# A change to a kernel

A Trainium2 kernel in raw Bass for eight cores. Each change is traced through the code before it is run; then its result is given, and at the end why.

## The inputs

From the reference program:

~~~python
kernel_name = 'mk_conv_preact_d4_conv_nchw1024_r4_341577'
~~~

The reference program's inputs, by name, type and shape, before any split over the cores:

~~~text
x: float32 [16, 256, 32, 32]
L0_conv_W: float32 [8, 32, 288]
L0_conv_b: float32 [8, 32]
L1_conv_weight: float32 [256, 256]
L1_conv_bias: float32 [256, 1]
L2_conv_w_qkv: float32 [768, 256]
L2_conv_w_lin: float32 [256, 256, 1, 1]
L2_conv_b_lin: float32 [256]
L3_conv_w_qkv: float32 [768, 256]
L3_conv_w_lin: float32 [256, 256, 1, 1]
L3_conv_b_lin: float32 [256]
~~~

## The kernel

This version passes the check below. Parts that the changes do not touch are left out, as marked.

~~~python
from collections import namedtuple
from contextlib import ExitStack
import concourse.bass as bass
import numpy as np
from concourse import mybir
F32 = mybir.dt.float32
ALU = mybir.AluOpType
ACT = mybir.ActivationFunctionType
AX = mybir.AxisListType
CORES = 8
P = 128
ALL_B, C, HH, WW = 16, 256, 32, 32
B = ALL_B // CORES
N = HH * WW
CH = C // P
GN_EPS = 1e-5
CG = 32
GH = P // CG
K = 3
TAPS = K * K
PADW = WW + K - 1
ROWS = 16
PART = ROWS + K - 1
PIECES = CH * 2
HEADS, D = 16, 16
I = D // 2
TOK4 = N // C
SCALE = D ** -0.5
BANK = 512
U = C // P
Q, KEY = 0, 1
SQ = 32
TB = P // SQ
S = SQ // TB
TL = 2
TH = SQ // TL
A, Bs = 0, 1
EVENTS = [("conv0", 0), ("conv0", 1), ("conv1", 0), ("conv1", 1), (A, 0), (A, 1)]
EV = {e: i for i, e in enumerate(EVENTS)}
Tile = namedtuple("Tile", "layer batch j t")
TILES = [Tile(layer, b, j, (layer * B + b) * TOK4 + j) for layer in (A, Bs) for b in range(B) for j in range(TOK4)]
LAST = len(TILES) - 1
ZEROS = 6
def tile(t):
# ... lines 45 to 57 stand in the diff
            return ctx.enter_context(nc.sbuf_tensor(name, shape, F32))
# ... lines 59 to 65 stand in the diff
        w0_sb = sb("w0_sb", [P, PIECES, TAPS + 1, CG])
        ones = sb("ones", [P, BANK])
        w1_sb = sb("w1_sb", [P, CH, C])
        wq_sb = sb("wq_sb", [P, 2, CH, 3 * C])
# ... lines 70 to 93 stand in the diff
        RA, RB, E = ([[sb(f"{n}{w}{i}", [P, U, C]) for i in range(2)] for w in (Q, KEY)] for n in ("RA", "RB", "E"))
        peak, total, rtotal = (sb(n, [P, 2, 2, U, HEADS]) for n in ("peak", "total", "rtotal"))
        KZ = [sb(f"KZ{i}", [P, D, U + 1, HEADS]) for i in range(2)]
        QZ = [sb(f"QZ{i}", [P, HEADS, U + 1, D]) for i in range(2)]
        KT = [sb(f"KT{i}", [P, TH, U * D, TL]) for i in range(2)]
        QT = [sb(f"QT{i}", [P, TH, U * HEADS, TL]) for i in range(2)]
        VT = [sb(f"VT{i}", [P, TH, D, TL]) for i in range(2)]
        o_sb = [sb(f"o_sb{i}", [P, D, U, HEADS]) for i in range(2)]
        lin_sb = [sb(f"lin_sb{i}", [P, CH, C]) for i in range(2)]
        V4 = sb("V4", [P, TB, TH, D, TL])
# ... lines 104 to 129 stand in the diff
        vt_done, v4_done = sem("vt_done"), sem("v4_done")
        add_done = (sem("addq_done"), sem("addk_done"))
        peak_done = (sem("peakq_done"), sem("peakk_done"))
        sub_done = (sem("subq_done"), sem("subk_done"))
        exp_done = (sem("expq_done"), sem("expk_done"))
        sum_done = (sem("sumq_done"), sem("sumk_done"))
        rsum_done = (sem("rsumq_done"), sem("rsumk_done"))
        div_done = (sem("divq_done"), sem("divk_done"))
        kt_done, qt_done = sem("kt_done"), sem("qt_done")
        ctx_sum, ctx_done, o_sum, o_done = sem("ctx_sum"), sem("ctx_done"), sem("o_sum"), sem("o_done")
        lin_done, w_done, out_done, last_out = sem("lin_done"), sem("w_done"), sem("out_done"), sem("last_out")
        stored = [sem(f"stored{i}") for i in range(2)]
        block = ctx.enter_context(nc.Block())
        def bn_count(e):
            return sum(CH * (TOK4 if kind == A else 2) for kind, _ in EVENTS[:e + 1])
        @block.sync
        def _(sp):
            def load_x(b):
                for m in range(CH):
                    sp.dma_start(X[:, b, m, :], x[b, m * P:(m + 1) * P, :]).then_inc(x_loaded[b][m], 16)
            def load_pieces(b):
# ... lines 151 to 157 stand in the diff
            sp.dma_start(w1_sb[:], w1).then_inc(w1_loaded, 16)
            sp.dma_start(b1_sb[:], b1).then_inc(w1_loaded, 16)
            load_x(1)
            sp.dma_start(wq_sb[:, A], wq[:, A]).then_inc(attn_loaded[A], 16)
            sp.dma_start(rope_sb[:], rope).then_inc(attn_loaded[A], 16)
            sp.dma_start(wl_sb[:, A], wl[:, A]).then_inc(attn_loaded[A], 16)
            sp.dma_start(bl_sb[:], bl).then_inc(attn_loaded[A], 16)
            sp.dma_start(wq_sb[:, Bs], wq[:, Bs]).then_inc(attn_loaded[Bs], 16)
            sp.dma_start(wl_sb[:, Bs], wl[:, Bs]).then_inc(attn_loaded[Bs], 16)
            for t in TILES[:LAST]:
                if t.layer == Bs:
                    sp.wait_ge(out_done, t.t + 1)
                    sp.dma_start(y[t.batch, :, t.j * C:(t.j + 1) * C].rearrange("(m p) n -> p m n", p=P),
                                 lin_sb[t.t % 2][:]).then_inc(stored[t.t % 2], 16)
            t = TILES[LAST]
            for m in range(CH):
                sp.wait_ge(last_out, m + 1)
                sp.dma_start(y[t.batch, m * P:(m + 1) * P, t.j * C:(t.j + 1) * C], lin_sb[LAST % 2][:, m, :]
                             ).then_inc(stored[LAST % 2], 16)
            for i in range(2):
# ... lines 178 to 203 stand in the diff
                        for g in range(GH):
# ... lines 205 to 259 stand in the diff
            def q(t):
                pe.wait_ge(xn_dve, t.t // TOK4 + 1)
                bank_free(t, rot_done[Q])
                for u in range(U):
                    for k in range(CH):
                        last = pe.matmul(q_bank[t.t][:, u * C:(u + 1) * C],
                                         XQ[t.batch][:, k, t.j * C + u * P:t.j * C + (u + 1) * P],
                                         wq_sb[:, t.layer, k, 0:C], start=k == 0, stop=k == CH - 1)
                last.then_inc(q_done, 1)
            def kv(t):
                pe.wait_ge(xn_act, t.t // TOK4 + 1)
                bank_free(t, rot_done[KEY], vt_done)
                for u in range(U):
                    for k in range(CH):
                        last = pe.matmul(kv_pair[t.t][:, u * BANK:(u + 1) * BANK],
                                         XN[t.batch][:, k, t.j * C + u * P:t.j * C + (u + 1) * P],
                                         wq_sb[:, t.layer, k, C:3 * C], start=k == 0, stop=k == CH - 1)
                last.then_inc(kv_done, 1)
            def context(t):
# ... lines 279 to 282 left out
                for s in range(S):
                    for cg in range(TB):
                        tok = s * TB + cg
                        out = CT[cg * SQ:(cg + 1) * SQ, s * TB * D:(s + 1) * TB * D].rearrange("p (b e) -> p b e", b=TB)
                        last = pe.matmul(out, KT[t.t % 2][:, tok // TL, :, tok % TL], V4[:, :, tok // TL, :, tok % TL],
                                         start=True, stop=True, tile_position=(0, cg * SQ))
                last.then_inc(ctx_sum, 1)
            def attend(t):
# ... lines 291 to 297 left out
                for s in range(S):
                    for tb in range(TB):
                        tok = tb * S + s
                        out = OT[tb * SQ:(tb + 1) * SQ, s * TB * D:(s + 1) * TB * D].rearrange("p (b e) -> p b e", b=TB)
                        last = pe.matmul(out, QT[t.t % 2][:, tok // TL, :, tok % TL], C4[:, :, tok // TL, :, tok % TL],
                                         start=True, stop=True, tile_position=(0, tb * SQ))
                last.then_inc(o_sum, 1)
            def linear(t):
# ... lines 306 to 308 left out
                for m in range(CH):
                    for u in range(U):
                        last = pe.matmul(W[:, m * C:(m + 1) * C], wl_sb[:, t.layer, u, m * P:(m + 1) * P],
                                         o_sb[t.t % 2][:, :, u, :], start=u == 0, stop=u == U - 1)
                last.then_inc(lin_done, 1)
            pe.wait_ge(attn_loaded[A], 16 * 4)
# ... lines 315 to 356 stand in the diff
        @block.scalar
        def _(act):
            def normalize_pieces(b):
                act.wait_ge(x_norm_ready, b + 1)
# ... lines 361 to 368 stand in the diff
                act.wait_ge(norm_ready, EV["conv0", b] + 1)
                for m in range(CH):
                    normalize(EV["conv0", b], b, XN[b][:, m, :], X[:, b, m, :], m).then_inc(xn1_done, 1)
            for b in range(B):
                normalize_pieces(b)
            for b in range(B):
                pointwise_input(b)
            def attention_input(layer, b):
                if layer == A:
                    act.wait_ge(l1_done, b * 4 + 4)
                    e = EV["conv1", b]
                else:
                    act.wait_ge(kv_done, (b + 1) * TOK4)
                    e = EV[A, b]
                act.wait_ge(norm_ready, e + 1)
                for m in range(CH):
                    last = normalize(e, b, XN[b][:, m, :].rearrange("p (j c) -> p j c", j=TOK4),
                                     X[:, b, m, :].rearrange("p (c j) -> p j c", j=TOK4), m)
                last.then_inc(xn_act, 1)
# ... lines 388 to 390 left out
            def spread_v(t, squares):
# ... lines 392 to 395 left out
                for tb in squares:
                    rows = slice(tb * SQ, (tb + 1) * SQ)
                    last = act.activation(V4[rows, tb], VT[t.t % 2][rows], ACT.Copy)
                if squares[-1] == TB - 1:
                    last.then_inc(v4_done, 1)
            def spread_context(t):
# ... lines 402 to 404 left out
                for cg in range(TB):
                    rows = slice(cg * SQ, (cg + 1) * SQ)
                    last = act.activation(C4[rows, cg].rearrange("p a e b -> p a b e"),
                                          CT[rows, :].rearrange("p (s b e) -> p b s e", s=S, b=TB),
                                          ACT.Copy, scale=SCALE)
                last.then_inc(ctx_done, 1)
            def leave_linear(t):
                if t.t >= 2:
                    act.wait_ge(out_done, t.t - 1)
                if t.t >= B * TOK4 + 2:
                    act.wait_ge(stored[t.t % 2], 16 * ((t.t - B * TOK4) // 2))
                act.wait_ge(lin_done, t.t + 1)
                for m in range(CH):
                    last = act.activation(lin_sb[t.t % 2][:, m, :], W[:, m * C:(m + 1) * C], ACT.Identity,
                                          bias=bl_sb[:, t.layer, m:m + 1])
                last.then_inc(w_done, 1)
# ... lines 421 to 427 left out
            act.wait_ge(zeros_done, ZEROS)
            act.wait_ge(attn_loaded[A], 16 * 4)
            soften(TILES[0])
            exp(TILES[1], KEY)
            for t in TILES:
                n1, p, new = tile(t.t + 1), tile(t.t - 1), input_at(t)
                spread_context(t)
                if new and new[0] == Bs:
                    attention_input(*new)
                if n1:
                    soften(n1)
                if new and new[0] == A:
                    attention_input(*new)
                if p:
# ... lines 442 to 516 stand in the diff
                dve.tensor_tensor(X[:, b, m, :], X[:, b, m, :], TS[:, m, :], ALU.add).then_inc(res_done, 1)
            def conv0_stats(b, m):
                if b or m:
                    dve.wait_ge(res_pool, b * CH + m)
                else:
# ... lines 522 to 544 stand in the diff
            conv0_stats(0, 0)
            conv0_stats(0, 1)
            gn(EV["conv0", 0])
            for m in range(CH):
                trade(1, m)
            def attention_input(layer, b):
                if layer == Bs:
                    dve.wait_ge(q_done, (b + 1) * TOK4)
                e = EV["conv1" if layer == A else A, b]
                dve.wait_ge(norm_ready, e + 1)
                for m in range(CH):
                    for u in range(U):
                        last = dve.tensor_scalar(
# ... lines 558 to 560 left out
                last.then_inc(xn_dve, 1)
            def rotate(t, w):
# ... lines 563 to 574 left out
                dve.wait_ge(q_done if w == Q else kv_done, t.t + 1)
                dve.tensor_tensor(ra, src, cos, ALU.mult)
                dve.tensor_tensor(rb[x0], src[x1], sin[x0], ALU.mult)
                dve.tensor_tensor(rb[x1], src[x0], sin[x1], ALU.mult).then_inc(rot_done[w], 1)
            def softmax_axis(a, w):
                return a[:].rearrange("p u (m n) -> p u m n", n=D)
            def peaks(t, w):
                dve.wait_ge(add_done[w], t.t + 1)
                dve.tensor_reduce(peak[:, t.t % 2, w], softmax_axis(RA[w][t.t % 2], w), AX.X, ALU.max).then_inc(peak_done[w], 1)
            def sums(t, w):
                dve.wait_ge(exp_done[w], t.t + 1)
                dve.tensor_reduce(total[:, t.t % 2, w], softmax_axis(E[w][t.t % 2], w), AX.X, ALU.add).then_inc(sum_done[w], 1)
# ... lines 587 to 593 left out
            def transpose_k(t):
                if t.t >= 2:
                    dve.wait_ge(ctx_sum, t.t - 1)
                dve.wait_ge(div_done[KEY], t.t + 1)
                for u in range(U):
                    last = dve.transpose(KT[t.t % 2][:, :, u * D:(u + 1) * D, :].rearrange("p a d b -> p d a b"),
                                         KZ[t.t % 2][:, :, u:u + 2, :])
                last.then_inc(kt_done, 1)
            def transpose_q(t):
                if t.t >= 2:
                    dve.wait_ge(o_sum, t.t - 1)
                dve.wait_ge(div_done[Q], t.t + 1)
                for u in range(U):
                    last = dve.transpose(QT[t.t % 2][:, :, u * HEADS:(u + 1) * HEADS, :].rearrange("p a h b -> p h a b"),
                                         QZ[t.t % 2][:, :, u:u + 2, :])
                last.then_inc(qt_done, 1)
            def transpose_o(t):
                if t.t >= 2:
                    dve.wait_ge(lin_done, t.t - 1)
                dve.wait_ge(o_sum, t.t + 1)
                dve.transpose(o_sb[t.t % 2][:].rearrange("p e u h -> p e (u h)"),
                              OT.rearrange("p (t e) -> p e t", e=D)).then_inc(o_done, 1)
            def statistics(t):
                dve.wait_ge(out_done, t.t + 1)
                for m in range(CH):
# ... lines 619 to 660 stand in the diff
                        rotate(n1, Q)
# ... lines 662 to 669 stand in the diff
                if t.t == 0:
                    rotate(third, KEY)
                if n1:
                    if t.t:
                        peaks(n1, Q)
                    sums(n1, KEY)
                if t.t == 0:
                    rotate(third, Q)
                    transpose_v(third)
                transpose_o(t)
                if n1:
# ... lines 681 to 690 stand in the diff
            for m in range(CH):
                dve.scalar_tensor_tensor(out=lin_sb[LAST % 2][:, m, :], in0=W[:, m * C:(m + 1) * C],
                                         scalar=bl_sb[:, t.layer, m:m + 1],
                                         in1=X[:, t.batch, m, t.j * C:(t.j + 1) * C],
                                         op0=ALU.add, op1=ALU.add).then_inc(last_out, 1)
        @block.gpsimd
# ... lines 697 to 715 stand in the diff
                pool.tensor_tensor(X[:, b, m, :], X[:, b, m, :], TS[:, m, :], ALU.add).then_inc(res_pool, 1)
            pool.wait_ge(half_done, 1)
            for b in range(B):
                x_gn(b)
            add_traded(0, 1)
            gn(EV["conv0", 0])
            for m in range(CH):
                add_traded(1, m)
            pool.wait_ge(zeros_done, ZEROS)
# ... lines 725 to 727 left out
            def rows(a):
# ... lines 729 to 731 left out
            def add(t, w):
                pool.wait_ge(rot_done[w], t.t + 1)
                ra = RA[w][t.t % 2][:]
                pool.tensor_tensor(ra, ra, RB[w][t.t % 2][:], ALU.add).then_inc(add_done[w], 1)
            def sub(t, w):
                pool.wait_ge(peak_done[w], t.t + 1)
                ra = rows(RA[w][t.t % 2][:])
                pool.tensor_tensor(ra, ra, spread(peak, t, w), ALU.subtract).then_inc(sub_done[w], 1)
            def divide(t, w):
                pool.wait_ge(rsum_done[w], t.t + 1)
                if t.t >= 2:
                    pool.wait_ge(qt_done if w == Q else kt_done, t.t - 1)
                i = t.t % 2
                out = (QZ if w == Q else KZ)[i][:, :, 0:U + 1:2, :].rearrange("p m u n -> p u m n")
                pool.tensor_tensor(out, rows(E[w][i][:]), spread(rtotal, t, w), ALU.mult).then_inc(div_done[w], 1)
            def residual(t):
                pool.wait_ge(w_done, t.t + 1)
                now = X[:, t.batch, :, t.j * C:(t.j + 1) * C]
                new = now if t.layer == A else lin_sb[t.t % 2][:]
                pool.tensor_tensor(new, lin_sb[t.t % 2][:], now, ALU.add).then_inc(out_done, 1)
            def each(stage, t):
                for w in (KEY, Q):
                    stage(t, w)
            first, second = TILES[0:2]
            for stage, t in ((add, first), (sub, first), (add, second)):
                each(stage, t)
            for w in (KEY, Q):
                divide(first, w)
# ... lines 760 to 776 stand in the diff
    import concourse.bacc as bacc
    from concourse.bass_utils import run_bass_kernel_spmd
    def halves(v):
        v = np.asarray(v)
        v = v.reshape(CH, P, -1).transpose(1, 0, 2)
        return np.ascontiguousarray(v[:, :, 0] if v.shape[2] == 1 else v)
    def qkv(w):
        q, k, v = np.asarray(w).reshape(HEADS, 3, D, C).transpose(1, 0, 2, 3)
        return halves(np.concatenate([a.reshape(C, C) for a in (q, k.transpose(1, 0, 2), v.transpose(1, 0, 2))]).T)
    def layers(of, *vs):
        return np.ascontiguousarray(np.stack([of(v) for v in vs], axis=1))
    tokens = np.arange(N, dtype=np.float32).reshape(U, P, TOK4).transpose(1, 2, 0)
    tokens = np.stack([tokens.reshape(SQ, TB, TOK4, U).transpose(1, 0, 2, 3).reshape(P, TOK4, U), tokens], axis=1)
    freq = (np.float32(1) / np.float32(10000) ** (np.arange(0, D, 2, dtype=np.float32) / np.float32(D))).astype(np.float32)
# ... lines 791 to 798 stand in the diff
    bias = np.zeros((CH, GH, CG, 1, CG), np.float32)
    bias[:, :, 0, 0, :] = np.asarray(L0_conv_b).reshape(CH, GH, CG)
    w0 = np.concatenate([w0, bias], axis=3)
    w0 = turned([w0[q // 2] for q in range(PIECES)])
    def pieces(image):
        image = np.pad(image, ((0, 0), (1, 1), (1, 1))).reshape(CH, GH, CG, PADW, PADW)
        rows = [image[q // 2, :, :, q % 2 * ROWS:q % 2 * ROWS + PART] for q in range(PIECES)]
        return turned(rows).reshape(P, PIECES, PART * PADW)
    shared = {
        "w0": np.ascontiguousarray(w0),
        "w1": halves(np.asarray(L1_conv_weight).T), "b1": halves(np.asarray(L1_conv_bias).reshape(C)),
# ... lines 810 to 816 stand in the diff
             "x": np.ascontiguousarray(images[core].reshape(B, C, N)), **shared} for core in range(CORES)]
    nc = bacc.Bacc("TRN2", target_bir_lowering=False, num_devices=1)
    args = [nc.dram_tensor(n, a.shape, mybir.dt.from_np(a.dtype), kind="ExternalInput").ap() for n, a in maps[0].items()]
    y = nc.dram_tensor("y", (B, C, N), F32, kind="ExternalOutput").ap()
    build(nc, *args, y)
    r = run_bass_kernel_spmd(nc, maps, core_ids=list(range(CORES)))
    return np.concatenate([r.results[core]["y"] for core in range(CORES)]).reshape(ALL_B, C, HH, WW)
~~~

## The check

Each version is built for the chip and then run in the instruction-level simulator with its race detector on. The run must end, and the outputs must be finite and agree with the reference within bounds. A version can fail by a data race, a semaphore race, a deadlock, NaN or inf, wrong values, a read of memory that it has not written, or a refusal by the build. The simulator fills memory that was never written with NaN and refuses most reads of bytes that still belong to an earlier tile.

## Change 1, to the kernel above

~~~diff
--- before.py
+++ after.py
@@ -45,13 +45,10 @@
     return TILES[t] if 0 <= t <= LAST else None
 def ends(t):
     return t and t.layer == A and t.j == TOK4 - 1
-def norm_at(t):
-    p3 = tile(t.t - 3)
-    return EV[A, p3.batch] if ends(p3) else None
 def input_at(t):
     p3 = tile(t.t - 3)
     return (A, 1) if t.t == 1 else (Bs, p3.batch) if ends(p3) else None
-def build(nc, xr, x, w0, w1, b1, wq, wl, bl, rope, group_in, y):
+def build(nc, xr, x, w0, w1, b1, wq, wl, bl, rope, y):
     ctx = ExitStack()
     with ctx:
         def sb(name, shape):
@@ -59,7 +56,6 @@
         def sem(name):
             return ctx.enter_context(nc.semaphore(name))
         X = sb("X", [P, B, CH, N])
-        group = sb("group", [P, 3, P])
         rope_sb = sb("rope_sb", [P, 2, TOK4, U, 2, D])
         b1_sb = sb("b1_sb", [P, CH])
         bl_sb = sb("bl_sb", [P, 2, CH])
@@ -70,24 +66,21 @@
         wl_sb = sb("wl_sb", [P, 2, CH, C])
         ne = len(EVENTS)
         bn6 = sb("bn6", [P, ne, CH, TOK4, 6])
-        mv = sb("mv", [P, ne, CH, 2])
-        gn_means = sb("gn_means", [P, ne, CH])
-        gn_d = sb("gn_d", [P, ne, CH])
-        gn_dd = sb("gn_dd", [P, ne, CH])
-        gn_dv = sb("gn_dv", [P, ne, CH])
-        gn_nm = sb("gn_nm", [P, ne, CH])
-        gn_ve = sb("gn_ve", [P, ne, CH])
-        mhalf = sb("mhalf", [P, CH])
-        norm = sb("norm", [P, ne, 2, CH])
+        stats = sb("stats", [P, ne, 2, SQ])
+        folded = sb("folded", [P, ne, 3, SQ])
+        group_mv = sb("group_mv", [P, ne, 2, TB])
+        group_ve = sb("group_ve", [P, ne, TB])
+        mhalf = sb("mhalf", [P, TB])
+        group_norm = sb("group_norm", [P, ne, 2, TB])
+        norm = sb("norm", [P, ne, 2, SQ])
         XR = [sb(f"XR{b}", [P, PIECES, PART, PADW]) for b in range(B)]
         x_bn6 = sb("x_bn6", [P, B, PIECES, 6])
-        x_mv = sb("x_mv", [P, B, PIECES, 2])
-        x_rhs = sb("x_rhs", [P, B, 2, 2, CH])
-        x_d = sb("x_d", [P, B, 2, CH])
-        x_dd = sb("x_dd", [P, B, 2, CH])
-        x_nm = sb("x_nm", [P, B, 2, CH])
-        x_ve = sb("x_ve", [P, B, 2, CH])
-        x_norm = sb("x_norm", [P, B, 2, 2, CH])
+        x_stats = sb("x_stats", [P, B, 2, 2, SQ])
+        x_folded = sb("x_folded", [P, B, 2, 3, SQ])
+        x_group_mv = sb("x_group_mv", [P, B, 2, TB])
+        x_group_ve = sb("x_group_ve", [P, B, TB])
+        x_group_norm = sb("x_group_norm", [P, B, 2, TB])
+        x_norm = sb("x_norm", [P, B, 2, 2, SQ])
         TS = sb("TS", [P, CH, N])
         XN = [sb(f"XN{b}", [P, CH, N]) for b in range(B)]
         XQ = [sb("XQ0", [P, CH, N])[:], TS[:]]
@@ -104,26 +97,26 @@
         C4 = sb("C4", [P, TB, TH, D, TL])
         pairs = [ctx.enter_context(nc.psum_tensor(f"pair{i}", [P, U * BANK], F32)) for i in range(4)]
         banks = [pair[:, c * BANK:(c + 1) * BANK] for pair in pairs for c in range(2)]
-        CV = pairs[0:CH]
-        QB, CT, OT, W, GN = banks[2:7]
-        kv_pair = [pairs[2 if t.t == 1 else 0] for t in TILES]
-        q_bank = [banks[7] if t.t == 1 else QB for t in TILES]
-        L1 = [OT, W, banks[7], CT]
+        CV = [pairs[b * CH:(b + 1) * CH] for b in range(B)]
+        L1 = [banks[b * 4:(b + 1) * 4] for b in range(B)]
+        QB, CT, OT, W = banks[2:6]
+        SPARE = banks[7]
+        kv_pair = [pairs[3 if t.t == 1 else 0] for t in TILES]
+        q_bank = [OT if t.t == 1 else QB for t in TILES]
         KV = [pair[:].rearrange("p (u w n) -> p u w n", u=U, w=2) for pair in kv_pair]
-        XGN = GN[:, 2 * ne * CH:2 * ne * CH + B * 2 * PIECES].rearrange("p (b k c m) -> p b k c m", b=B, k=2, c=2)
         xr_loaded = [[sem(f"xr_loaded{b}{q}") for q in range(PIECES)] for b in range(B)]
         x_loaded = [[sem(f"x_loaded{b}{m}") for m in range(CH)] for b in range(B)]
-        group_loaded, w0_loaded, w1_loaded = sem("group_loaded"), sem("w0_loaded"), sem("w1_loaded")
+        w0_loaded, w1_loaded = sem("w0_loaded"), sem("w1_loaded")
         attn_loaded = [sem(f"attn_loaded{layer}") for layer in (A, Bs)]
-        half_done, ones_done, zeros_done = sem("half_done"), sem("ones_done"), sem("zeros_done")
-        x_bn_done, x_aggr_done, x_gn_rhs, x_gn_sum = sem("x_bn_done"), sem("x_aggr_done"), sem("x_gn_rhs"), sem("x_gn_sum")
-        x_gn_diff, x_gn_sq, x_gn_var, x_gn_rstd = sem("x_gn_diff"), sem("x_gn_sq"), sem("x_gn_var"), sem("x_gn_rstd")
+        ones_done, half_done, counts_done, zeros_done = sem("ones_done"), sem("half_done"), sem("counts_done"), sem("zeros_done")
+        x_bn_done, x_aggr_done, x_fold_done, x_mv_done = sem("x_bn_done"), sem("x_aggr_done"), sem("x_fold_done"), sem("x_mv_done")
+        x_ve_done, x_rstd_done, x_shift_done = sem("x_ve_done"), sem("x_rstd_done"), sem("x_shift_done")
         x_norm_ready, x_normed_act, x_normed_dve = sem("x_norm_ready"), sem("x_normed_act"), sem("x_normed_dve")
         conv_done = sem("conv_done")
         ts_done = [sem(f"ts_done{m}") for m in range(CH)]
         res_done, res_pool = sem("res_done"), sem("res_pool")
-        bn_done, aggr_done, gn_rhs, gn_sum = sem("bn_done"), sem("aggr_done"), sem("gn_rhs"), sem("gn_sum")
-        gn_diff, gn_sq, gn_var, gn_rstd, norm_ready = sem("gn_diff"), sem("gn_sq"), sem("gn_var"), sem("gn_rstd"), sem("norm_ready")
+        bn_done, aggr_done, fold_done, mv_done = sem("bn_done"), sem("aggr_done"), sem("fold_done"), sem("mv_done")
+        ve_done, rstd_done, shift_done, norm_ready = sem("ve_done"), sem("rstd_done"), sem("shift_done"), sem("norm_ready")
         xn1_done, l1_done, l1_sum = sem("xn1_done"), sem("l1_done"), sem("l1_sum")
         xn_act, xn_dve, kv_done, q_done = sem("xn_act"), sem("xn_dve"), sem("kv_done"), sem("q_done")
         rot_done = (sem("rotq_done"), sem("rotk_done"))
@@ -151,7 +144,6 @@
                 for q in range(PIECES):
                     sp.dma_start(XR[b][:, q].rearrange("p r c -> p (r c)"), xr[b, :, q, :]).then_inc(xr_loaded[b][q], 16)
             load_pieces(0)
-            sp.dma_start(group[:], group_in).then_inc(group_loaded, 16)
             sp.dma_start(w0_sb[:], w0).then_inc(w0_loaded, 16)
             load_pieces(1)
             load_x(0)
@@ -178,26 +170,11 @@
                 sp.wait_ge(stored[i], 16 * (B * TOK4 // 2 + (CH - 1) * (i == LAST % 2)))
         @block.tensor
         def _(pe):
-            def gn(e, k):
-                pe.wait_ge(gn_rhs, 2 * e + k + 1)
-                pe.matmul(GN[:, (2 * e + k) * CH:(2 * e + k + 1) * CH], group[:, 0], (gn_means, gn_dv)[k][:, e, :],
-                          start=True, stop=True).then_inc(gn_sum, 1)
-            def x_gn(b, k):
-                pe.wait_ge(x_gn_rhs, 2 * b + k + 1)
-                for c in range(2):
-                    pe.matmul(XGN[:, b, k, c], group[:, 0], x_rhs[:, b, k, c], start=True, stop=False)
-                    last = pe.matmul(XGN[:, b, k, c], group[:, 1 + c], x_rhs[:, b, k, 1 - c], start=False, stop=True)
-                last.then_inc(x_gn_sum, 1)
-            def grouped(b, taps):
-                if taps[0] == 0:
-                    pe.wait_ge(x_normed_act, (b + 1) * 2)
-                    pe.wait_ge(x_normed_dve, (b + 1) * 2)
-                    if b:
-                        for m in range(CH):
-                            pe.wait_ge(ts_done[m], b)
-                    else:
-                        pe.wait_ge(ones_done, 1)
-                for tap in taps:
+            def grouped(b):
+                pe.wait_ge(x_normed_act, (b + 1) * 2)
+                pe.wait_ge(x_normed_dve, (b + 1) * 2)
+                pe.wait_ge(w0_loaded, 16)
+                for tap in range(TAPS + 1):
                     kh, kw = divmod(tap, K)
                     for q in range(PIECES):
                         m, c = divmod(q, 2)
@@ -205,55 +182,34 @@
                             r = (g + q) % GH
                             rows = slice(r * CG, (r + 1) * CG)
                             image = XR[b][rows, q, kh:kh + ROWS, kw:kw + WW] if tap < TAPS else ones[rows, :]
-                            last = pe.matmul(CV[m][g * CG:(g + 1) * CG, c * BANK:(c + 1) * BANK], w0_sb[rows, q, tap, :],
+                            last = pe.matmul(CV[b][m][g * CG:(g + 1) * CG, c * BANK:(c + 1) * BANK], w0_sb[rows, q, tap, :],
                                              image, start=tap == 0, stop=tap == TAPS, tile_position=(r * CG, g * CG))
-                if taps[-1] == TAPS:
-                    last.then_inc(conv_done, 1)
-            def pointwise(b, q, ks=range(CH)):
-                mo, c = divmod(q, 2)
-                if ks[0] == 0:
-                    if b:
-                        pe.wait_ge(l1_sum, (b - 1) * 4 + q + 1)
-                    elif q == 3:
-                        pe.wait_ge(ts_done[1], B)
-                for k in ks:
-                    pe.wait_ge(xn1_done, b * CH + k + 1)
-                    last = pe.matmul(L1[q], w1_sb[:, k, mo * P:(mo + 1) * P],
-                                     XN[b][:, k, c * BANK:(c + 1) * BANK], start=k == 0, stop=k == CH - 1)
-                if ks[-1] == CH - 1:
+                last.then_inc(conv_done, 1)
+            def pointwise(b):
+                for m in range(CH):
+                    pe.wait_ge(ts_done[m], b + 1)
+                for q in range(4):
+                    mo, c = divmod(q, 2)
+                    for k in range(CH):
+                        pe.wait_ge(xn1_done, b * CH + k + 1)
+                        last = pe.matmul(L1[b][q], w1_sb[:, k, mo * P:(mo + 1) * P],
+                                         XN[b][:, k, c * BANK:(c + 1) * BANK], start=k == 0, stop=k == CH - 1)
                     last.then_inc(l1_done, 1)
-            flat0 = w0_sb[:].rearrange("p q t o -> p (q t o)")
-            def keep_clock(n, bank=QB):
+            def keep_clock(n, bank=SPARE):
                 for _ in range(n):
-                    pe.matmul(bank, flat0[:, 0:P], flat0[:, 0:BANK], start=True, stop=True)
-            pe.wait_ge(group_loaded, 16)
-            for k in range(2):
-                x_gn(0, k)
-            pe.wait_ge(w0_loaded, 16)
-            keep_clock(3, banks[7])
-            grouped(0, range(5))
-            x_gn(1, 0)
-            grouped(0, range(5, 7))
-            x_gn(1, 1)
-            grouped(0, range(7, TAPS + 1))
-            grouped(1, range(5))
-            gn(EV["conv0", 0], 0)
-            grouped(1, range(5, 7))
-            gn(EV["conv0", 0], 1)
-            grouped(1, range(7, TAPS + 1))
+                    pe.matmul(bank, ones[:, 0:P], ones[:], start=True, stop=True)
+            pe.wait_ge(ones_done, 1)
+            pe.wait_ge(xr_loaded[0][2], 16)
+            keep_clock(6)
+            for b in range(B):
+                grouped(b)
             pe.wait_ge(w1_loaded, 32)
-            for quarter in range(4):
-                pointwise(0, quarter)
-            for k in range(2):
-                gn(EV["conv0", 1], k)
-            keep_clock(4)
-            for k in range(2):
-                gn(EV["conv1", 0], k)
-            for quarter in range(2):
-                pointwise(1, quarter)
+            pointwise(0)
+            pe.wait_ge(ts_done[1], B)
+            keep_clock(5)
             def bank_free(t, *done):
                 if t.t == 1:
-                    pe.wait_ge(l1_sum, B * 4 - 1)
+                    pe.wait_ge(l1_sum, B * 4)
                 elif t.t:
                     for d in done:
                         pe.wait_ge(d, 1 if t.t == 2 else t.t)
@@ -315,42 +271,32 @@
             first, second, third = TILES[0:3]
             kv(first)
             q(first)
-            for quarter in range(2, 4):
-                pointwise(1, quarter)
+            pointwise(1)
             kv(second)
-            gn(EV["conv1", 1], 0)
             q(second)
-            gn(EV["conv1", 1], 1)
             kv(third)
             q(third)
             pe.wait_ge(attn_loaded[Bs], 16 * 2)
             for t in TILES:
-                n2, p, e = t.t and tile(t.t + 2), tile(t.t - 1), norm_at(t)
-                if e:
-                    gn(e, 0)
+                n2, p = t.t and tile(t.t + 2), tile(t.t - 1)
                 if t.t == LAST:
                     linear(p)
                 context(t)
                 if t.t == 0:
-                    pe.wait_ge(rot_done[Q], 2)
-                    keep_clock(2, banks[7])
+                    keep_clock(2, W)
                 if t.t == LAST:
-                    keep_clock(2, banks[7])
+                    keep_clock(2)
                 elif p:
                     linear(p)
                 if t.t == LAST - 1:
-                    keep_clock(2, banks[7])
-                if e:
-                    gn(e, 1)
-                elif n2:
+                    keep_clock(2)
+                if n2:
                     q(n2)
                 attend(t)
                 if t.t == 0:
-                    keep_clock(3, banks[7])
+                    keep_clock(3, W)
                 elif t.t >= LAST - 1:
-                    keep_clock(1, banks[7])
-                if e:
-                    q(n2)
+                    keep_clock(1)
                 if n2:
                     kv(n2)
             linear(TILES[LAST])
@@ -361,8 +307,8 @@
                 for q in range(2):
                     m, c = divmod(q, 2)
                     inside = XR[b][:, q, 1 - c:1 - c + ROWS + 1, 1:1 + WW]
-                    act.activation(inside, inside, ACT.Identity, bias=x_norm[:, b, 1, c, m:m + 1],
-                                   scale=x_norm[:, b, 0, c, m:m + 1]).then_inc(x_normed_act, 1)
+                    act.activation(inside, inside, ACT.Identity, bias=x_norm[:, b, c, 1, m:m + 1],
+                                   scale=x_norm[:, b, c, 0, m:m + 1]).then_inc(x_normed_act, 1)
             def normalize(e, b, dst, src, m):
                 return act.activation(dst, src, ACT.Identity, bias=norm[:, e, 1, m:m + 1], scale=norm[:, e, 0, m:m + 1])
             def pointwise_input(b):
@@ -442,75 +388,74 @@
                     leave_linear(p)
         @block.vector
         def _(dve):
-            def gn_start(e):
+            def gn_fold(e):
                 dve.wait_ge(bn_done, bn_count(e))
                 count = TOK4 if EVENTS[e][0] == A else 2
                 for m in range(CH):
-                    last = dve.bn_aggr(mv[:, e, m, :], bn6[:, e, m, 0:count, :])
+                    last = dve.bn_aggr(stats[:, e, :, m], bn6[:, e, m, 0:count, :])
                 last.then_inc(aggr_done, 1)
                 dve.wait_ge(aggr_done, e + 1)
-                dve.tensor_copy(gn_means[:, e, :], mv[:, e, :, 0]).then_inc(gn_rhs, 1)
-            def gn_spread(e):
-                dve.wait_ge(gn_sum, 2 * e + 1)
-                mean = GN[:, 2 * e * CH:(2 * e + 1) * CH]
-                dve.tensor_tensor(gn_d[:, e, :], mv[:, e, :, 0], mean, ALU.subtract).then_inc(gn_diff, 1)
-                dve.tensor_scalar(gn_nm[:, e, :], mean, -1.0, None, ALU.mult)
-                dve.wait_ge(gn_diff, e + 1)
-                dve.tensor_tensor(gn_dd[:, e, :], gn_d[:, e, :], gn_d[:, e, :], ALU.mult).then_inc(gn_sq, 1)
-                dve.wait_ge(gn_sq, e + 1)
-                dve.tensor_tensor(gn_dv[:, e, :], gn_dd[:, e, :], mv[:, e, :, 1], ALU.add).then_inc(gn_rhs, 1)
+                dve.transpose(folded[:, e, 1:3], stats[:, e]).then_inc(fold_done, 1)
+                dve.wait_ge(fold_done, e + 1)
+                for g in range(TB):
+                    last = dve.bn_aggr(group_mv[:, e, :, g], folded[:, e, :, g * 8:(g + 1) * 8].rearrange("p s c -> p c s"))
+                last.then_inc(mv_done, 1)
+                dve.wait_ge(mv_done, e + 1)
+                dve.tensor_scalar(group_ve[:, e], group_mv[:, e, 1], GN_EPS, None, ALU.add).then_inc(ve_done, 1)
             def gn_end(e):
-                dve.wait_ge(gn_sum, 2 * e + 2)
-                dve.tensor_scalar(gn_ve[:, e, :], GN[:, (2 * e + 1) * CH:(2 * e + 2) * CH], GN_EPS, None,
-                                  ALU.add).then_inc(gn_var, 1)
+                dve.wait_ge(rstd_done, e + 1)
+                dve.scalar_tensor_tensor(out=group_norm[:, e, 1], in0=group_mv[:, e, 0], scalar=-1.0, in1=group_norm[:, e, 0],
+                                         op0=ALU.mult, op1=ALU.mult).then_inc(shift_done, 1)
+                dve.wait_ge(shift_done, e + 1)
+                dve.transpose(norm[:, e], group_norm[:, e].unsqueeze(3).to_broadcast([P, 2, TB, 8])).then_inc(norm_ready, 1)
             def gn(e):
-                gn_start(e)
-                gn_spread(e)
+                gn_fold(e)
                 gn_end(e)
             def half_stats(e, b, m, c):
                 dve.bn_stats(bn6[:, e, m, c, :], X[:, b, m, c * BANK:(c + 1) * BANK]).then_inc(bn_done, 1)
-            def x_stats(b):
+            def x_fold(b):
                 for q in range(PIECES):
+                    m, c = divmod(q, 2)
                     dve.wait_ge(xr_loaded[b][q], 16)
                     dve.bn_stats(x_bn6[:, b, q, :], XR[b][:, q, 1:1 + ROWS, 1:1 + WW]).then_inc(x_bn_done, 1)
-            def x_gn_start(b):
-                dve.wait_ge(x_bn_done, PIECES * (b + 1))
-                for q in range(PIECES):
-                    last = dve.bn_aggr(x_mv[:, b, q, :], x_bn6[:, b, q:q + 1, :])
-                last.then_inc(x_aggr_done, 1)
-                dve.wait_ge(x_aggr_done, b + 1)
-                dve.tensor_copy(x_rhs[:, b, 0], x_mv[:, b, :, 0].rearrange("p (m c) -> p c m", m=CH)).then_inc(x_gn_rhs, 1)
-            def x_gn_spread(b):
-                dve.wait_ge(x_gn_sum, 2 * b + 1)
-                dve.wait_ge(x_gn_rhs, 2 * b + 1)
-                dve.scalar_tensor_tensor(out=x_d[:, b], in0=XGN[:, b, 0], scalar=-0.5, in1=x_rhs[:, b, 0],
-                                         op0=ALU.mult, op1=ALU.add).then_inc(x_gn_diff, 1)
-                dve.tensor_scalar(x_nm[:, b], XGN[:, b, 0], -0.5, None, ALU.mult)
-                dve.wait_ge(x_gn_diff, b + 1)
-                dve.tensor_tensor(x_dd[:, b], x_d[:, b], x_d[:, b], ALU.mult).then_inc(x_gn_sq, 1)
-                dve.wait_ge(x_gn_sq, b + 1)
-                dve.tensor_tensor(x_rhs[:, b, 1], x_dd[:, b], x_mv[:, b, :, 1].rearrange("p (m c) -> p c m", m=CH),
-                                  ALU.add).then_inc(x_gn_rhs, 1)
+                    dve.wait_ge(x_bn_done, PIECES * b + q + 1)
+                    dve.bn_aggr(x_stats[:, b, c, :, m], x_bn6[:, b, q:q + 1, :]).then_inc(x_aggr_done, 1)
+                dve.wait_ge(x_aggr_done, PIECES * (b + 1))
+                dve.transpose(x_folded[:, b, 0, 1:3], x_stats[:, b, 0])
+                for r in range(GH):
+                    here, there = (slice(i * SQ, (i + 1) * SQ) for i in (r, (r + 1) % GH))
+                    last = dve.transpose(x_folded[here, b, 1, 1:3], x_stats[there, b, 1])
+                last.then_inc(x_fold_done, 1)
+                dve.wait_ge(x_fold_done, b + 1)
+                for g in range(TB):
+                    last = dve.bn_aggr(x_group_mv[:, b, :, g],
+                                       x_folded[:, b, :, :, g * 8:(g + 1) * 8].rearrange("p k s c -> p k c s"))
+                last.then_inc(x_mv_done, 1)
+                dve.wait_ge(x_mv_done, b + 1)
+                dve.tensor_scalar(x_group_ve[:, b], x_group_mv[:, b, 1], GN_EPS, None, ALU.add).then_inc(x_ve_done, 1)
             def x_gn_end(b):
-                dve.wait_ge(x_gn_sum, 2 * b + 2)
-                dve.tensor_scalar(x_ve[:, b], XGN[:, b, 1], 0.5, GN_EPS, ALU.mult, ALU.add).then_inc(x_gn_var, 1)
-            def x_gn(b):
-                x_gn_start(b)
-                x_gn_spread(b)
-                x_gn_end(b)
+                dve.wait_ge(x_rstd_done, b + 1)
+                dve.scalar_tensor_tensor(out=x_group_norm[:, b, 1], in0=x_group_mv[:, b, 0], scalar=-1.0,
+                                         in1=x_group_norm[:, b, 0], op0=ALU.mult, op1=ALU.mult).then_inc(x_shift_done, 1)
+                dve.wait_ge(x_shift_done, b + 1)
+                dve.transpose(x_norm[:, b, 0], x_group_norm[:, b].unsqueeze(3).to_broadcast([P, 2, TB, 8]))
+                for r in range(GH):
+                    here, there = (slice(i * SQ, (i + 1) * SQ) for i in (r, (r + 1) % GH))
+                    last = dve.transpose(x_norm[there, b, 1], x_group_norm[here, b].unsqueeze(3).to_broadcast([SQ, 2, TB, 8]))
+                last.then_inc(x_norm_ready, 1)
             def normalize_pieces(b):
                 dve.wait_ge(x_norm_ready, b + 1)
                 for q in range(2, PIECES):
                     m, c = divmod(q, 2)
                     inside = XR[b][:, q, 1 - c:1 - c + ROWS + 1, 1:1 + WW]
-                    dve.tensor_scalar(inside, inside, x_norm[:, b, 0, c, m:m + 1], x_norm[:, b, 1, c, m:m + 1],
+                    dve.tensor_scalar(inside, inside, x_norm[:, b, c, 0, m:m + 1], x_norm[:, b, c, 1, m:m + 1],
                                       ALU.mult, ALU.add).then_inc(x_normed_dve, 1)
             def trade(b, m):
                 if b:
                     dve.wait_ge((res_done, res_pool)[m], 1)
                 dve.wait_ge(conv_done, b + 1)
                 dve.transpose(TS[:, m, :].rearrange("p (w o) -> p w o", w=WW),
-                              CV[m][:].rearrange("p (h w) -> p w h", h=HH)).then_inc(ts_done[m], 1)
+                              CV[b][m][:].rearrange("p (h w) -> p w h", h=HH)).then_inc(ts_done[m], 1)
             def add_traded(b, m):
                 dve.wait_ge(ts_done[m], b + 1)
                 dve.wait_ge(x_loaded[b][m], 16)
@@ -522,23 +467,20 @@
                     dve.wait_ge(res_done, 1)
                 for c in range(2):
                     half_stats(EV["conv0", b], b, m, c)
-            def pointwise_sum(b, quarters):
-                for q in quarters:
-                    m, c = divmod(q, 2)
-                    now = X[:, b, m, c * BANK:(c + 1) * BANK]
-                    dve.wait_ge(l1_done, b * 4 + q + 1)
-                    dve.scalar_tensor_tensor(out=now, in0=L1[q], scalar=b1_sb[:, m:m + 1], in1=now,
-                                             op0=ALU.add, op1=ALU.add).then_inc(l1_sum, 1)
-            def pointwise_stats(b, quarters):
-                for q in quarters:
-                    dve.wait_ge(l1_sum, b * 4 + q + 1)
-                    half_stats(EV["conv1", b], b, *divmod(q, 2))
-            x_stats(0)
-            x_gn(0)
-            normalize_pieces(0)
-            x_stats(1)
-            x_gn(1)
-            normalize_pieces(1)
+            def pointwise_sum(b, q):
+                m, c = divmod(q, 2)
+                now = X[:, b, m, c * BANK:(c + 1) * BANK]
+                dve.wait_ge(l1_done, b * 4 + q + 1)
+                dve.scalar_tensor_tensor(out=now, in0=L1[b][q], scalar=b1_sb[:, m:m + 1], in1=now,
+                                         op0=ALU.add, op1=ALU.add).then_inc(l1_sum, 1)
+            def pointwise_stats(b, q):
+                dve.wait_ge(l1_sum, b * 4 + q + 1)
+                half_stats(EV["conv1", b], b, *divmod(q, 2))
+            dve.wait_ge(counts_done, 3)
+            for b in range(B):
+                x_fold(b)
+                x_gn_end(b)
+                normalize_pieces(b)
             for m in range(CH):
                 trade(0, m)
             add_traded(0, 0)
@@ -619,42 +561,40 @@
                     dve.bn_stats(bn6[:, EV[A, t.batch], m, t.j, :], X[:, t.batch, m, t.j * C:(t.j + 1) * C]).then_inc(bn_done, 1)
             dve.wait_ge(w1_loaded, 32)
             dve.wait_ge(attn_loaded[A], 16 * 4)
+            for q in range(2):
+                pointwise_sum(0, q)
+                pointwise_stats(0, q)
             conv0_stats(1, 0)
-            pointwise_sum(0, range(2))
+            for q in range(2, 4):
+                pointwise_sum(0, q)
+                pointwise_stats(0, q)
             conv0_stats(1, 1)
-            gn_start(EV["conv0", 1])
-            pointwise_sum(0, range(2, 4))
-            gn_spread(EV["conv0", 1])
-            pointwise_stats(0, range(2))
+            gn_fold(EV["conv0", 1])
+            gn_fold(EV["conv1", 0])
             gn_end(EV["conv0", 1])
-            pointwise_stats(0, range(2, 4))
-            gn(EV["conv1", 0])
+            gn_end(EV["conv1", 0])
             attention_input(A, 0)
             first, second, third = TILES[0:3]
-            pointwise_sum(1, range(2))
-            pointwise_stats(1, range(2))
             rotate(first, KEY)
             rotate(first, Q)
             transpose_v(first)
             peaks(first, KEY)
             peaks(first, Q)
-            pointwise_sum(1, range(2, 4))
-            pointwise_stats(1, range(2, 4))
-            gn_start(EV["conv1", 1])
+            for q in range(4):
+                pointwise_sum(1, q)
+                pointwise_stats(1, q)
+            gn_fold(EV["conv1", 1])
             sums(first, KEY)
+            gn_end(EV["conv1", 1])
             rotate(second, KEY)
-            gn_spread(EV["conv1", 1])
             sums(first, Q)
             rotate(second, Q)
-            gn_end(EV["conv1", 1])
             peaks(second, KEY)
             transpose_v(second)
             transpose_k(first)
             peaks(second, Q)
             for t in TILES:
-                n1, pp, e, new = tile(t.t + 1), tile(t.t - 2), norm_at(t), input_at(t)
-                if e:
-                    gn_spread(e)
+                n1, pp, new = tile(t.t + 1), tile(t.t - 2), input_at(t)
                 if n1:
                     if t.t > 1:
                         rotate(n1, KEY)
@@ -662,8 +602,6 @@
                         transpose_v(n1)
                     if t.t:
                         peaks(n1, KEY)
-                    if e:
-                        gn_end(e)
                 transpose_q(t)
                 if new:
                     attention_input(*new)
@@ -681,10 +619,12 @@
                     sums(n1, Q)
                 if pp and pp.layer == A:
                     statistics(pp)
+                if ends(pp):
+                    gn_fold(EV[A, pp.batch])
                 if n1:
                     transpose_k(n1)
                 if ends(pp):
-                    gn_start(EV[A, pp.batch])
+                    gn_end(EV[A, pp.batch])
             t = TILES[LAST]
             dve.wait_ge(lin_done, LAST + 1)
             dve.wait_ge(stored[LAST % 2], 16 * (B * TOK4 // 2 - 1))
@@ -697,19 +637,18 @@
         def _(pool):
             pool.memset(ones[:], 1.0).then_inc(ones_done, 1)
             pool.memset(mhalf[:], -0.5).then_inc(half_done, 1)
+            pool.memset(stats[:], 0.0).then_inc(counts_done, 1)
+            pool.memset(x_stats[:], 0.0).then_inc(counts_done, 1)
+            pool.memset(folded[:, :, 0], 1.0)
+            pool.memset(x_folded[:, :, :, 0], 1.0).then_inc(counts_done, 1)
             for zeros in (*(z[:, :, 1, :] for z in KZ + QZ), V4[:], C4[:]):
                 pool.memset(zeros, 0.0).then_inc(zeros_done, 1)
             def x_gn(b):
-                pool.wait_ge(x_gn_var, b + 1)
-                pool.tensor_tensor(x_norm[:, b, 0], x_ve[:, b], mhalf[:].unsqueeze(1).to_broadcast([P, 2, CH]),
-                                   ALU.pow).then_inc(x_gn_rstd, 1)
-                pool.wait_ge(x_gn_rstd, b + 1)
-                pool.tensor_tensor(x_norm[:, b, 1], x_nm[:, b], x_norm[:, b, 0], ALU.mult).then_inc(x_norm_ready, 1)
+                pool.wait_ge(x_ve_done, b + 1)
+                pool.tensor_tensor(x_group_norm[:, b, 0], x_group_ve[:, b], mhalf[:], ALU.pow).then_inc(x_rstd_done, 1)
             def gn(e):
-                pool.wait_ge(gn_var, e + 1)
-                pool.tensor_tensor(norm[:, e, 0, :], gn_ve[:, e, :], mhalf[:], ALU.pow).then_inc(gn_rstd, 1)
-                pool.wait_ge(gn_rstd, e + 1)
-                pool.tensor_tensor(norm[:, e, 1, :], gn_nm[:, e, :], norm[:, e, 0, :], ALU.mult).then_inc(norm_ready, 1)
+                pool.wait_ge(ve_done, e + 1)
+                pool.tensor_tensor(group_norm[:, e, 0], group_ve[:, e], mhalf[:], ALU.pow).then_inc(rstd_done, 1)
             def add_traded(b, m):
                 pool.wait_ge(ts_done[m], b + 1)
                 pool.wait_ge(x_loaded[b][m], 16)
@@ -760,17 +699,17 @@
                 sub(second, w)
             gn(EV["conv1", 1])
             for t in TILES:
-                n1, pp, e = tile(t.t + 1), tile(t.t - 2), norm_at(t)
+                n1, pp = tile(t.t + 1), tile(t.t - 2)
                 if pp:
                     residual(pp)
                 if n1:
                     if t.t:
                         each(add, n1)
-                    if e:
-                        gn(e)
                     if t.t:
                         each(sub, n1)
                     each(divide, n1)
+                if ends(pp):
+                    gn(EV[A, pp.batch])
             residual(TILES[LAST - 1])
 def kernel(x, L0_conv_W, L0_conv_b, L1_conv_weight, L1_conv_bias, L2_conv_w_qkv, L2_conv_w_lin, L2_conv_b_lin,
            L3_conv_w_qkv, L3_conv_w_lin, L3_conv_b_lin):
@@ -791,8 +730,6 @@
     angle = tokens[..., None] * freq
     cos, sin = np.cos(angle), np.sin(angle)
     rope = np.stack([np.concatenate([cos, cos], axis=-1), np.concatenate([-sin, sin], axis=-1)], axis=-2).astype(np.float32)
-    in_group = np.kron(np.eye(P // 8, dtype=np.float32), np.full((8, 8), 1 / 8, np.float32))
-    groups = np.stack([in_group, np.roll(in_group, CG, axis=0), np.roll(in_group, -CG, axis=0)], axis=1)
     def turned(parts):
         return np.stack([np.concatenate([parts[q][(r - q) % GH] for r in range(GH)]) for q in range(PIECES)], axis=1)
     w0 = np.asarray(L0_conv_W).reshape(CH, GH, CG, CG, TAPS).transpose(0, 1, 3, 4, 2)
@@ -810,7 +747,7 @@
         "wq": layers(qkv, L2_conv_w_qkv, L3_conv_w_qkv),
         "wl": layers(lambda w: halves(np.asarray(w).reshape(C, C).T), L2_conv_w_lin, L3_conv_w_lin),
         "bl": layers(halves, L2_conv_b_lin, L3_conv_b_lin),
-        "rope": np.ascontiguousarray(rope), "group_in": np.ascontiguousarray(groups),
+        "rope": np.ascontiguousarray(rope),
     }
     images = np.asarray(x).reshape(CORES, B, C, HH, WW)
     maps = [{"xr": np.stack([pieces(image) for image in images[core]]),
~~~

### Trace

1. The diff, in order.
- `norm_at` and the `group_in` input are removed, along with `group`, `mv`, `gn_*` and `x_d…x_ve`. New SBUF: `stats`, `folded`, `group_mv`, `group_ve`, `group_norm` and their `x_` twins; `mhalf` is [P, TB]; `norm` and `x_norm` end in SQ.
- PSUM: `CV[b]` and `L1[b]` each get four banks, `SPARE` is bank 7, tile 1's kv goes to pair 3 and its q to OT (bank 4). The GN bank goes.
- Semaphores: `counts_done`, `fold_done`, `mv_done`, `ve_done`, `rstd_done`, `shift_done` and `x_` versions.
- TensorE: the group matmuls are removed, `grouped` and `pointwise` are simplified, `keep_clock` reads `ones`, and a `rot_done[Q]` wait at t = 0 goes.
- ScalarE: `x_norm` indices are swapped.
- VectorE: group statistics go through 32×32 transposes, `gn_end` now waits for GpSimd, and the `gn_*` calls move.
- GpSimd: four memsets are added, `gn` does only the pow, and the loop's `gn` moves to the end of the body.
- Host: `groups` and its map entry are removed.

2. Space. `stats` takes 6·2·32·4 = 1536 bytes, `folded` 2304, `norm` 1536, `x_stats` 1024, `x_folded` 1536 and `x_norm` 1024, with a few hundred more for the small ones. `group` gives back 1536. The large visible tensors come to roughly 180 KiB, against about 208 KiB usable. Space is not the concern.

3. Does the folded statistic mean the right thing? `stats[:, e, :, m]` gets mean and variance at columns m = 0, 1, with the other columns zeroed by the memset. `dve.transpose(folded[:, e, 1:3], stats[:, e])` turns two 32×32 blocks, so partitions 0 and 1 of each quadrant hold 32 channels along the free dimension. With the count row at 1.0, `bn_aggr` takes eight triples (1, mean, var). Idle partitions give variance 0, plus 1e-5, and a finite pow. The final broadcast transpose puts group p // 8 back on partition p, column m. `norm[:, e, 0, m:m + 1]` matches.

4. Do the rotated pieces match? Piece q has channel block (r − q) % 4 on quadrant r. For c = 0 that is r − 2m, and for c = 1 it is r − 2m − 1, so quadrant r + 1 at c = 1 has the channels of quadrant r at c = 0. `here, there = r, (r + 1) % GH` reads exactly that. The return transpose writes `x_norm[there, b, 1]` from `here`. ScalarE reads `x_norm[:, b, c, 0, m]`, which fits. These transposes have one SBUF input, so the two-input quadrant hang on the Trainium skill's "VectorE: DVE Perf Modes" page does not arise.

5. Are the count rows written in time? `folded[:, :, 0]` carries no increment, but the following `x_folded` memset makes the third `counts_done`. Each Q7 core goes to the next instruction only after its share of the previous one (the Trainium skill, "GPSIMD Engine Reference"), so completion of the later memset on all cores covers the earlier one. VectorE waits for 3 before anything. This closes.

6. PSUM reuse at the start. `pointwise(0)` writes banks 0–3 (CV[0]) after `ts_done[m] >= 1`. `keep_clock(5)` on bank 7 follows `ts_done[1] >= 2`, after CV[1][1] was read. `kv(first)` in banks 0 and 1 waits `xn_act >= 1`, which goes through `norm_ready >= 3` and thus through all four `pointwise_sum(0, q)`. `pointwise(1)` writes banks 4–7 after both `ts_done >= 2`. `kv(second)` waits `l1_sum >= 8` before banks 6 and 7.

7. With the `rot_done[Q] >= 2` wait removed, can `attend(0)` overwrite OT while `rotate(second, Q)` reads it? The waits at the head of `attend` are left out. On VectorE `rotate(second, Q)` stands before `transpose_q(first)`, and that queue is strict FIFO, so any wait for the first `qt_done` covers it. `keep_clock(2, W)` uses bank 5, whose last reader is covered by `l1_sum >= 8`. No fault is shown here.

8. Handshake of `gn`. Formerly VectorE's `gn_end` waited only on `gn_sum` from TensorE, and GpSimd finished the norm on its own. Now VectorE's `gn_end(e)` begins `dve.wait_ge(rstd_done, e + 1)`, incremented only by GpSimd's `gn(e)`. So each GpSimd `gn` must be reachable without VectorE work behind that `gn_end`. For x with b = 0, GpSimd goes memsets, `x_gn(0)`; nothing there needs later VectorE work. For event 0, GpSimd does `add_traded(0, 1)`, whose `ts_done[1]` comes from `trade(0, 1)`, ahead of `gn(EV["conv0", 0])` on VectorE. Fine.

9. Events 1 and 2. VectorE folds both, then ends both. GpSimd's corresponding calls are not printed; they would fall in left-out lines after `add_traded(1, m)`, where nothing printed blocks.

10. Event 3, `("conv1", 1)`. VectorE's new order is: `gn_fold(EV["conv1", 1])`, `sums(first, KEY)`, `gn_end(EV["conv1", 1])`, `rotate(second, KEY)`. So VectorE stands at `rstd_done >= 4` before it has issued any rotate of the second tile; `rot_done[KEY]` and `rot_done[Q]` are 1 each.
GpSimd's order is `((add, first), (sub, first), (add, second))`, then per w `divide(first, w)` and `sub(second, w)`, and only then `gn(EV["conv1", 1])`. `add(second, KEY)` begins `pool.wait_ge(rot_done[w], t.t + 1)`, that is `rot_done[KEY] >= 2`.

11. Can another increment open either wait? `rstd_done` comes once per event from `gn`; events 0, 1 and 2 make 3, and the only printed call for event 3 is the one behind `sub(second, w)`. `rot_done[KEY]` is incremented only by the last op of `rotate(t, KEY)`; the second comes from `rotate(second, KEY)`, which is behind the VectorE wait on the same queue. Each engine waits for the other: VectorE needs the fourth `rstd_done`, GpSimd the second `rot_done[KEY]`. In the earlier version VectorE's `gn_spread` and `gn_end` needed only TensorE there, so this cycle is new.

12. The remaining place: in the tile loop GpSimd's `gn(EV[A, pp.batch])` follows `each(divide, n1)`, and VectorE's `gn_end` follows `transpose_k(n1)`, which already needs those divides. No cycle there.

13. Forecast. The cycle of step 10 holds on every schedule, because both orders are fixed program orders, and it comes before any output is stored. No printed line gives an earlier race or wrong value. The remaining doubt is a builder refusal of the strided `bn_aggr` or the broadcast transpose, which no line supports. The run should stop with VectorE and GpSimd waiting on each other.

Verdict before the run: it deadlocks (chance of passing: 3 in 100).

### Result

The version failed with a data race.

~~~text
RaceCondition: Single-core race (core 0)
READ(bn6) without proper synchronization with prior op WRITE(bn6) which is DVE instruction #82, but this READ is only synchronized with DVE instructions through #80.
Prior Instruction I-2394 : DVE BNStats wait:S[res_pool]>=3 out=[dt.float32@bn6_set+72:[[288, 128], [1, 6]]] in=[dt.float32@X_set+3072:[[4096, 128], [1, 512]]]  update:S[bn_done]++1
Current Instruction I-2398 : DVE BNStatsAggregate out=[dt.float32@stats_set+65:[[384, 128], [32, 2]]] in=[dt.float32@bn6_set+72:[[288, 128], [1, 12]]]  update:S[aggr_done]++1
~~~

## Trying a fix

The message says that `bn_aggr` of event 1 reads `bn6` at +72 while DVE #82 may still be writing it; the read is ordered only through #80. Offset 72 is event 1, m = 1. `bn_count(1)` is 4 + 4 = 8, which fits counting by event. The change interleaves `pointwise_stats(0, q)`: bn_done is 4 after event 0, then 6, 8 after `conv0_stats(1, 0)`, 10, and 12 after `conv0_stats(1, 1)`. Eight therefore opens before #82, the eleventh increment. The fold has to wait for 12, `bn_count` of event 2, which keeps the new order; swapping the folds would break `aggr_done`. Later folds follow event order. The cycle of step 10 stands behind this fault: GpSimd's fourth `rstd_done` must precede its add of the second tile.

~~~diff
--- before.py
+++ after.py
@@ -570,4 +570,5 @@
                 pointwise_stats(0, q)
             conv0_stats(1, 1)
+            dve.wait_ge(bn_done, bn_count(EV["conv1", 0]))
             gn_fold(EV["conv0", 1])
             gn_fold(EV["conv1", 0])
@@ -693,10 +694,11 @@
                     stage(t, w)
             first, second = TILES[0:2]
-            for stage, t in ((add, first), (sub, first), (add, second)):
+            for stage, t in ((add, first), (sub, first)):
                 each(stage, t)
+            gn(EV["conv1", 1])
+            each(add, second)
             for w in (KEY, Q):
                 divide(first, w)
                 sub(second, w)
-            gn(EV["conv1", 1])
             for t in TILES:
                 n1, pp = tile(t.t + 1), tile(t.t - 2)
~~~

All twelve increments are issued before the new wait, so it opens and covers both halves of event 1. The moved `gn` waits for `ve_done >= 4`, which VectorE gives after the first tile's peaks and the second image's pointwise sums; neither needs the second tile's add. `sub(first)` still precedes it, so the exponential that `sums(first, KEY)` awaits can run. Left-out waits, or a later race in PSUM reuse, remain the risk. Chance of passing: 84 in 100.

The patched version passed the check.

The run confirms both orders in the simulator; the patched version was not run on a chip. The patch cures the race: the wait for 12 includes both last halves, and the other counts precede them on VectorE's queue. No run tested the GpSimd move alone. "must precede" is too strong: `gn_end` could instead follow `peaks(second, Q)`. The move gives up starting `add(second, w)` before event 3's `gn`. `bn_count` still assumes event order.

## Why change 1 failed

Where nothing else, such as a drain or a chain of waits through another engine, orders a compute producer before the reader, a cumulative wait on one counter covers it only if its increment, or that of a later compute instruction on its engine, is among those that the threshold must count. That follows from the message and the code. Before the change, `gn_start(EV["conv0", 1])` stood ahead of every `pointwise_stats(0, …)`, so issue order and `EVENTS` order agreed.

The second fault has its own rule: two in-order queues deadlock when each places the increment that the other's wait needs behind its own wait. One of them may do so: the patched VectorE still issues `rotate(second, KEY)` behind its wait for the fourth `rstd_done`. It is read from the printed orders; no run stopped there.

Harm on a chip is unclear. The Trainium skill, "VectorE: DVE Perf Modes", says that DRAIN does not make a same-engine read-after-write safe. It also measured one intervening op removing stale reads, and here `bn_aggr` for m = 0 intervenes.

The trace in hindsight. No step visited `bn_done`. Step 9 passes over events 1 and 2 with "VectorE folds both, then ends both", and step 13 says "No printed line gives an earlier race". The sentence of step 13 is false, since the late `conv0_stats(1, 1)` and the wait for 8 are both printed. Both steps leave unasked whether `dve.wait_ge(bn_done, bn_count(e))` still counts the right event. Listing the increments in the new issue order would have shown it.

The cycle of steps 10 and 11 follows from the printed orders, but the run stopped earlier, at event 1, so no run showed it. The patched version lacks it: `gn(EV["conv1", 1])` now stands before `each(add, second)`. Step 13's ranking is wrong because event 1's fold precedes event 3's `gn_end` on the same queue. Step 12's reason is too wide: `transpose_k` waits for `div_done[KEY]`, not for the Q divide that also stands before GpSimd's `gn`. Its conclusion stands, since the patched version keeps that loop order and ran to its end.

To carry over. When a change reorders producers that share one counting semaphore, list the increments in the new order and check which producer supplies the count that each cumulative wait needs. On VectorE, same-engine order does not replace that wait.
